# A change to a kernel

A Trainium2 kernel in Tile. Each change is traced through the code before it is run; then its result is given, and at the end why.

## The inputs

From the reference program:

~~~python
kernel_name = 'mk_sandwich_d1_jaxref_r4_4ece8e'
~~~

The reference program's inputs, by name, type and shape:

~~~text
L0_attn_x: float32 [16, 512, 256]
L0_attn_in_proj_w: float32 [1288, 256]
L0_attn_conv_w: float32 [768, 4]
L0_attn_conv_b: float32 [768]
L0_attn_dt_bias: float32 [8]
L0_attn_A_log: float32 [8]
L0_attn_D: float32 [8]
L0_attn_norm_w: float32 [512]
L0_attn_out_proj_w: float32 [256, 512]
L0_ffn_W1: float32 [1024, 256]
L0_ffn_b1: float32 [1024]
L0_ffn_W2: float32 [256, 1024]
L0_ffn_b2: float32 [256]
~~~

## The kernel

This version passes the check below.

~~~python
from contextlib import ExitStack
import concourse.bass as bass
import concourse.tile as tile
from concourse import mybir
from concourse.masks import make_identity
from concourse._compat import with_exitstack
F32 = mybir.dt.float32
BF16 = mybir.dt.bfloat16
AF = mybir.ActivationFunctionType
ALU = mybir.AluOpType
AX = mybir.AxisListType
PSUM = bass.MemoryType.PSUM
P = 128
L = 512
NC = L // P
DM = 256
DI = 512
NST = 128
NH = 8
HD = 64
CONV = DI + 2 * NST
NCV = CONV // P
DPROJ = 2 * DI + 2 * NST + NH
ZD = DI + NH
ZH = ZD // 2
FF = 1024
NF = FF // P
EPS = 1e-5
ATANH = [1.0 / k for k in (17, 15, 13, 11, 9, 7, 5, 3)]
@with_exitstack
def mamba_ffn_kernel(
    ctx: ExitStack,
    tc: tile.TileContext,
    x: bass.AP,
    w_in: bass.AP,
    conv_w: bass.AP,
    conv_b: bass.AP,
    dt_bias: bass.AP,
    a_log: bass.AP,
    d_skip: bass.AP,
    norm_w: bass.AP,
    w_out: bass.AP,
    w1: bass.AP,
    b1: bass.AP,
    w2: bass.AP,
    b2: bass.AP,
    out: bass.AP,
):
    nc = tc.nc
    NB = x.shape[0]
    const = ctx.enter_context(tc.tile_pool(name="const", bufs=1))
    io = ctx.enter_context(tc.tile_pool(name="io", bufs=3))
    sa = ctx.enter_context(tc.tile_pool(name="sa", bufs=2))
    three = ctx.enter_context(tc.tile_pool(name="three", bufs=3))
    one = ctx.enter_context(tc.tile_pool(name="one", bufs=1))
    big = ctx.enter_context(tc.tile_pool(name="big", bufs=4))
    sb = ctx.enter_context(tc.tile_pool(name="sb", bufs=2))
    small = ctx.enter_context(tc.tile_pool(name="small", bufs=3))
    dram = ctx.enter_context(tc.tile_pool(name="dram", bufs=2, space=bass.MemoryType.DRAM))
    ps_a = ctx.enter_context(tc.tile_pool(name="ps_a", bufs=4, space=PSUM))
    ps_tr = ctx.enter_context(tc.tile_pool(name="ps_tr", bufs=2, space=PSUM))
    ps_c = ctx.enter_context(tc.tile_pool(name="ps_c", bufs=2, space=PSUM))
    xin = {}
    def load_x(b):
        xt = io.tile([P, NC, DM], F32, tag="xin", name=f"xin_{b}")
        nc.sync.dma_start(xt, x[b].rearrange("(c p) d -> p c d", p=P))
        xin[b] = xt
    load_x(0)
    ident = const.tile([P, P], F32)
    make_identity(nc, ident)
    ones = const.tile([P, P], F32)
    nc.gpsimd.memset(ones, 1.0)
    incl = const.tile([P, P], F32)
    nc.gpsimd.affine_select(
        out=incl, in_=ones, compare_op=ALU.is_ge, fill=0.0, base=0,
        pattern=[[1, P]], channel_multiplier=-1,
    )
    after = const.tile([P, P], F32)
    nc.gpsimd.affine_select(
        out=after, in_=ones, compare_op=ALU.is_gt, fill=0.0, base=0,
        pattern=[[-1, P]], channel_multiplier=1,
    )
    rhs_e = const.tile([P, NC, NH, P], BF16)
    lhs_e = const.tile([P, NC, P], BF16)
    def exponent_constants():
        nc.gpsimd.affine_select(
            out=rhs_e[:, 0], in_=rhs_e[:, 0], compare_op=ALU.is_ge, fill=-1e30, base=126,
            pattern=[[0, NH], [1, P]], channel_multiplier=-2,
        )
        yield 1.0
        for j in range(3):
            nc.gpsimd.affine_select(
                out=rhs_e[:, 0], in_=rhs_e[:, 0], compare_op=ALU.not_equal, fill=-1.0, base=-j,
                pattern=[[-3, NH], [0, P]], channel_multiplier=1,
            )
            yield 1.0
        for j in range(2):
            nc.gpsimd.affine_select(
                out=lhs_e, in_=lhs_e, compare_op=ALU.not_equal, fill=1.0, base=126 - j,
                pattern=[[0, NC], [1, P]], channel_multiplier=-2,
            )
            yield 1.0
        nc.gpsimd.memset(lhs_e[0:27], 1.0)
        for c in range(1, NC):
            nc.gpsimd.tensor_copy(rhs_e[:, c], rhs_e[:, 0])
            yield 1.0
    mhalf = const.tile([P, NC], F32)
    nc.gpsimd.memset(mhalf, -0.5)
    win_sb = const.tile([P, 2, DPROJ], F32)
    win_v = w_in.rearrange("(k p) n -> p k n", p=P)
    nc.sync.dma_start(win_sb[:, :, ZD:], win_v[:, :, DI : DI + CONV])
    cw_sb = const.tile([P, NCV, 4], F32)
    nc.scalar.dma_start(cw_sb, conv_w)
    cb_sb = const.tile([P, NCV], F32)
    nc.scalar.dma_start(cb_sb, conv_b)
    nc.sync.dma_start(win_sb[:, :, 0 : ZH - NH], win_v[:, :, 0 : ZH - NH])
    nc.sync.dma_start(win_sb[:, :, ZH - NH : ZH], win_v[:, :, DI + CONV :])
    nc.sync.dma_start(win_sb[:, :, ZH:ZD], win_v[:, :, ZH - NH : DI])
    for b in range(1, min(3, NB)):
        load_x(b)
    dtb = const.tile([P, NH], F32)
    nc.scalar.dma_start(dtb, dt_bias.partition_broadcast(P))
    alog = const.tile([P, NH], F32)
    nc.scalar.dma_start(alog, a_log.partition_broadcast(P))
    dsk = const.tile([P, NH], F32)
    nc.scalar.dma_start(dsk, d_skip.partition_broadcast(P))
    nw_sb = const.tile([P, DI // P], F32)
    nc.scalar.dma_start(nw_sb, norm_w)
    b1_sb = const.tile([P, NF], F32)
    nc.scalar.dma_start(b1_sb, b1)
    b2_sb = const.tile([P, DM], F32)
    nc.scalar.dma_start(b2_sb, b2.partition_broadcast(P))
    wo_sb = const.tile([P, DI // P, DM], F32)
    nc.sync.dma_start(wo_sb, w_out.rearrange("(k p) n -> p k n", p=P))
    w1_in = one.tile([P, NF, L], F32, tag="hT", name="w1_in")
    w1_sb = w1_in[:, 0 : 2 * FF // L, :].rearrange("p f t -> p (f t)").rearrange(
        "p (k n) -> p k n", k=2
    )
    nc.sync.dma_start(w1_sb, w1.rearrange("(k p) n -> p k n", p=P))
    w1_bf = const.tile([P, 2, FF], BF16)
    w2_sb = const.tile([P, NF, DM], F32)
    nc.sync.dma_start(w2_sb, w2.rearrange("(k p) n -> p k n", p=P))
    negA = const.tile([P, NH], F32)
    nc.scalar.activation(negA, alog, AF.Exp)
    nc.vector.tensor_scalar_mul(negA, negA, -1.0)
    def fold_norm():
        for k in range(DI // P):
            nc.vector.tensor_scalar_mul(wo_sb[:, k, :], wo_sb[:, k, :], nw_sb[:, k : k + 1])
    def ternary(w, low, dst, n):
        part = small.tile([P, 1], F32, tag="tpart", name=f"tpart_{n}")
        nc.vector.tensor_reduce(part, w, AX.XY, ALU.add, apply_absolute_value=True)
        yield 1.0
        tot = ps_tr.tile([P, 512], F32, tag="tr", name=f"ttot_{n}")
        nc.tensor.matmul(tot[:, 0:1], ones, part, start=True, stop=True)
        half = small.tile([P, 1], F32, tag="thalf", name=f"thalf_{n}")
        nc.vector.tensor_scalar(half, tot[:, 0:1], 1.0 / (DM * FF), 1e-8, ALU.mult, ALU.max)
        nc.vector.tensor_scalar_mul(half, half, 0.5)
        nhalf = small.tile([P, 1], F32, tag="tnhalf", name=f"tnhalf_{n}")
        nc.vector.tensor_scalar_mul(nhalf, half, -1.0)
        yield 1.0
        flat, to = w.rearrange("p k n -> p (k n)"), dst.rearrange("p k n -> p (k n)")
        for j in range(4):
            at = slice(j * 512, (j + 1) * 512)
            nc.vector.tensor_scalar(low[:, j, :], flat[:, at], nhalf, None, ALU.is_lt)
            nc.vector.scalar_tensor_tensor(
                to[:, at], flat[:, at], half, low[:, j, :], ALU.is_gt, ALU.subtract
            )
            yield 1.0
    def weights():
        fold_norm()
        yield 1.0
        yield from ternary(w1_sb, w1_in[:, 4:8, :], w1_bf, 1)
        yield from ternary(w2_sb, w1_in[:, 0:4, :], w2_sb, 2)
    class Norm:
        def __init__(self, src, name):
            self.src = src
            self.st = small.tile([P, NC, 6], F32, tag="st", name=f"st_{name}")
            self.mv = small.tile([P, NC, 2], F32, tag="mv", name=f"mv_{name}")
            self.rs = small.tile([P, NC], F32, tag="rs", name=f"rs_{name}")
        def stats(self, *chunks):
            for c in chunks:
                nc.vector.bn_stats(self.st[:, c, :], self.src[:, c, :])
                nc.vector.bn_aggr(self.mv[:, c, :], self.st[:, c, :])
        def scale(self, lo, hi):
            nc.vector.tensor_scalar_add(self.rs[:, lo:hi], self.mv[:, lo:hi, 1], EPS)
            nc.gpsimd.tensor_tensor(
                self.rs[:, lo:hi], self.rs[:, lo:hi], mhalf[:, lo:hi], ALU.pow
            )
        def apply(self, dst, *chunks):
            for c in chunks:
                nc.vector.tensor_scalar(
                    dst[:, c, :], self.src[:, c, :], self.mv[:, c, 0:1], self.rs[:, c : c + 1],
                    ALU.subtract, ALU.mult,
                )
    def transposed(dst, src, name):
        for k in range(2):
            pt = ps_tr.tile([P, 512], F32, tag="tr", name=f"pt_{name}_{k}")
            for c in range(NC):
                nc.tensor.transpose(
                    pt[:, c * P : (c + 1) * P], src[:, c, k * P : (k + 1) * P], ident
                )
            nc.scalar.copy(dst[:, k, :], pt)
    def heads(t):
        return t.rearrange("p (h d) -> p h d", h=NH)
    def stage_a(b):
        x1, x1T = normed.pop(b)
        xbc = sa.tile([P, NCV, L], F32, tag="xbc", name=f"xbc_{b}")
        zs = three.tile([P, NC, DI], F32, tag="zs", name=f"zs_{b}")
        dt = sa.tile([P, NC, NH], F32, tag="dt", name=f"dt_{b}")
        seqs[b] = dict(x1=x1, dt=dt, xbc=xbc, zs=zs)
        late = []
        halves = [(m, q) for m in range(NC) for q in range(2)]
        for m in range(NCV):
            pm = ps_a.tile([P, L], F32, tag="a", name=f"pm_{b}_{m}")
            for k in range(2):
                nc.tensor.matmul(
                    pm, win_sb[:, k, ZD + m * P : ZD + (m + 1) * P], x1T[:, k, :],
                    start=(k == 0), stop=(k == 1),
                )
            cv = sb.tile([P, L], F32, tag="cv", name=f"cv_{b}_{m}", bufs=3)
            nc.scalar.activation(cv, pm, AF.Copy, scale=cw_sb[:, m, 3:4])
            for j in range(1, 4):
                nc.vector.scalar_tensor_tensor(
                    cv[:, j:], pm[:, 0 : L - j], cw_sb[:, m, 3 - j : 4 - j], cv[:, j:],
                    ALU.mult, ALU.add,
                )
            while late:
                late.pop()()
            yield 1.7
            for zm, q in [halves.pop(0) for _ in range(1 + (m % 3 == 0))]:
                pz = ps_a.tile([P, L], F32, tag="a", name=f"pz_{b}_{zm}_{q}")
                for k in range(2):
                    nc.tensor.matmul(
                        pz[:, 0:ZH], x1T[:, k, zm * P : (zm + 1) * P],
                        win_sb[:, k, q * ZH : (q + 1) * ZH],
                        start=(k == 0), stop=(k == 1),
                    )
                if q == 0:
                    nc.scalar.activation(zs[:, zm, 0 : ZH - NH], pz[:, 0 : ZH - NH], AF.Silu)
                    nc.scalar.copy(dt[:, zm, :], pz[:, ZH - NH : ZH])
                else:
                    nc.scalar.activation(zs[:, zm, ZH - NH :], pz[:, 0:ZH], AF.Silu)
                yield 0.87
            if m == NCV - 1:
                neg = small.tile([P, NC * NH], F32, tag="sp_n", name=f"sp_n_{b}")
                df = dt.rearrange("p c h -> p (c h)")
                nc.vector.tensor_tensor(
                    dt, dt, dtb.unsqueeze(1).to_broadcast([P, NC, NH]), ALU.add
                )
                nc.vector.scalar_tensor_tensor(neg, df, -1.0, df, ALU.mult, ALU.min)
                nc.vector.tensor_scalar_min(neg, neg, -1e-7)
                sil = small.tile([P, NC * NH], F32, tag="sp_s", name=f"sp_s_{b}")
                seqs[b].update(neg=neg, sil=sil)
                late.append(lambda: nc.scalar.activation(sil, neg, AF.Silu))
            late.append(
                lambda m=m, cv=cv: nc.scalar.activation(
                    xbc[:, m, :], cv, AF.Silu, bias=cb_sb[:, m : m + 1]
                )
            )
        while late:
            late.pop(0)()
    def stage_a0(b):
        norm = Norm(xin[b], f"a{b}")
        norm.stats(0, 1)
        yield 0.2
        norm.stats(2, 3)
        norm.scale(0, NC)
        yield 0.2
        rs = norm.rs
        off = small.tile([P, NC], F32, tag="off", name=f"off_{b}")
        nc.vector.scalar_tensor_tensor(off, norm.mv[:, :, 0], -1.0, rs, ALU.mult, ALU.mult)
        yield 0.2
        x1 = three.tile([P, NC, DM], F32, tag="x1", name=f"x1_{b}")
        for c in range(NC):
            nc.scalar.activation(
                x1[:, c, :], xin[b][:, c, :], AF.Identity,
                bias=off[:, c : c + 1], scale=rs[:, c : c + 1],
            )
        yield 0.4
        x1T = one.tile([P, 2, L], F32, tag="x1T", name=f"x1T_{b}")
        transposed(x1T, x1, f"a{b}")
        normed[b] = x1, x1T
        yield 0.9
    def stage_a2(b):
        W = NC * NH
        dt, neg, sil = seqs[b]["dt"], seqs[b].pop("neg"), seqs[b].pop("sil")
        df = dt.rearrange("p c h -> p (c h)")
        z = small.tile([P, W], F32, tag="sp_z", name=f"sp_z_{b}")
        nc.vector.scalar_tensor_tensor(z, neg, 2.0, sil, ALU.mult, ALU.subtract)
        nc.vector.reciprocal(z, z)
        nc.vector.tensor_mul(z, z, sil)
        e = small.tile([P, W], F32, tag="sp_e", name=f"sp_e_{b}")
        nc.vector.tensor_mul(e, z, z)
        acc = small.tile([P, W], F32, tag="sp_a", name=f"sp_a_{b}")
        nc.vector.tensor_scalar_mul(acc, e, ATANH[0])
        for k in ATANH[1:]:
            nc.vector.scalar_tensor_tensor(acc, acc, k, e, ALU.add, ALU.mult)
        nc.vector.scalar_tensor_tensor(acc, acc, 1.0, z, ALU.add, ALU.mult)
        nc.vector.tensor_scalar_max(df, df, 0.0)
        nc.vector.scalar_tensor_tensor(df, acc, 2.0, df, ALU.mult, ALU.add)
        a = small.tile([P, NC, NH], F32, tag="a", name=f"a_{b}")
        nc.vector.tensor_tensor(a, dt, negA.unsqueeze(1).to_broadcast([P, NC, NH]), ALU.mult)
        yield 0.5
        sums_of(b, a)
        yield 0.5
    def stage_b0(b):
        s = seqs[b]
        s["dec"] = small.tile([P, 3, NC, NH], F32, tag="dec", name=f"dec_{b}")
        nc.scalar.activation(
            s["dec"].rearrange("p i c h -> p (i c h)"), s["sums"].rearrange("p i w -> p (i w)"),
            AF.Exp,
        )
        yield 0.1
    def sums_of(b, a):
        W = NC * NH
        af = a.rearrange("p c h -> p (c h)")
        pd = ps_tr.tile([P, 512], F32, tag="tr", name=f"pd_{b}")
        for i, tri in enumerate((incl, after, ones)):
            nc.tensor.matmul(pd[:, i * W : (i + 1) * W], tri, af, start=True, stop=True)
        nc.tensor.matmul(pd[0:W, 3 * W : 3 * W + P], af, incl, start=True, stop=True)
        sums = small.tile([P, 3, W], F32, tag="sums", name=f"sums_{b}")
        nc.vector.tensor_copy(sums.rearrange("p i w -> p (i w)"), pd[:, 0 : 3 * W])
        cum = pd[0:W, 3 * W : 3 * W + P]
        cp = small.tile([W, 3, P], BF16, tag="cp", name=f"cp_{b}", bufs=1)
        rest = small.tile([W, P], F32, tag="cr", name=f"cr_{b}", bufs=1)
        nc.vector.tensor_copy(cp[:, 0, :], cum)
        nc.vector.tensor_sub(rest, cum, cp[:, 0, :])
        nc.vector.tensor_copy(cp[:, 1, :], rest)
        nc.vector.tensor_sub(cp[:, 2, :], rest, cp[:, 1, :])
        away = dram.tile([NC, NH, 3, P], BF16, tag="away", name=f"away_{b}")
        nc.sync.dma_start(away.rearrange("c h j t -> (c h) j t"), cp)
        nc.sync.dma_start(
            lhs_e[0:24], away.rearrange("c h j t -> (h j) c t")
        )
        nc.sync.dma_start(
            rhs_e[24:27].rearrange("j c h t -> j (c h) t"),
            away.rearrange("c h j t -> j (c h) t"),
        )
        seqs[b]["sums"] = sums
    def stage_b1(b, lo, hi):
        mts = seqs[b].setdefault("mts", [])
        for c in range(lo, hi):
            n = f"{b}_{c}"
            mt = big.tile([P, NH, P], F32, tag="mt", name=f"mt_{n}")
            for q in range(2):
                hs = slice(4 * q, 4 * q + 4)
                pe = ps_a.tile([P, 512], F32, tag="a", name=f"pe_{n}_{q}")
                nc.tensor.matmul(
                    pe, lhs_e[:, c, :], rhs_e[:, c, hs, :].rearrange("p h t -> p (h t)"),
                    start=True, stop=True,
                )
                nc.scalar.activation(mt[:, hs, :].rearrange("p h t -> p (h t)"), pe, AF.Exp)
                yield 0.25
            mts.append(mt)
    def stage_b2(b):
        s = seqs[b]
        dt, xbc, zs, dec, mts = s["dt"], s["xbc"], s["zs"], s["dec"], s["mts"]
        def over_d(t):
            return t.unsqueeze(2).to_broadcast([P, NH, HD])
        ss = small.tile([P, NC], F32, tag="ss", name=f"ss_{b}")
        def prepare(c):
            n = f"{b}_{c}"
            tok = slice(c * P, (c + 1) * P)
            px = ps_a.tile([P, 512], F32, tag="a", name=f"px_{n}")
            for m in range(4):
                nc.tensor.transpose(px[:, m * P : (m + 1) * P], xbc[:, m, tok], ident)
            xdt = sb.tile([P, DI], F32, tag="xdt", name=f"xdt_{n}")
            nc.vector.tensor_tensor(heads(xdt), heads(px), over_d(dt[:, c, :]), ALU.mult)
            xd = sb.tile([P, DI], F32, tag="xd", name=f"xd_{n}")
            nc.vector.tensor_tensor(heads(xd), heads(px), over_d(dsk), ALU.mult)
            pg = ps_tr.tile([P, 512], F32, tag="tr", name=f"pg_{n}")
            nc.tensor.matmul(pg[:, 0:P], xbc[:, 4, tok], xbc[:, 5, tok], start=True, stop=True)
            nc.tensor.transpose(pg[:, P : 2 * P], xbc[:, 4, tok], ident)
            cbt = sb.tile([P, P], F32, tag="cbt", name=f"cbt_{n}")
            nc.vector.tensor_tensor(cbt, pg[:, 0:P], incl, ALU.mult)
            bT = xend = None
            if c < NC - 1:
                bT = sb.tile([P, P], F32, tag="bT", name=f"bT_{n}")
                nc.vector.tensor_copy(bT, pg[:, P : 2 * P])
                xend = sb.tile([P, DI], F32, tag="xend", name=f"xend_{n}")
                nc.gpsimd.tensor_tensor(
                    heads(xend), heads(xdt), over_d(dec[:, 1, c, :]), ALU.mult
                )
            nc.vector.scalar_tensor_tensor(
                mts[c], mts[c], 1.0, cbt.unsqueeze(1).to_broadcast([P, NH, P]), ALU.min, ALU.mult
            )
            return xdt, xd, bT, xend
        state = None
        ready = prepare(0)
        yield 0.8
        ready_1 = prepare(1)
        yield 0.8
        for c in range(NC):
            n = f"{b}_{c}"
            tok = slice(c * P, (c + 1) * P)
            xdt, xd, bT, xend = ready
            if c < NC - 1:
                pst = ps_a.tile([P, DI], F32, tag="a", name=f"pst_{n}")
                nc.tensor.matmul(pst, bT, xend, start=True, stop=True)
                nstate = sb.tile([P, DI], F32, tag="state", name=f"state_{n}")
                if c == 0:
                    nc.vector.tensor_copy(nstate, pst)
                else:
                    nc.gpsimd.tensor_tensor(
                        heads(nstate), heads(state), over_d(dec[:, 2, c, :]), ALU.mult
                    )
                    nc.vector.tensor_tensor(nstate, pst, nstate, ALU.add)
                yield 0.9
            py = ps_a.tile([P, DI], F32, tag="a", name=f"py_{n}")
            for h in range(NH):
                nc.tensor.matmul(
                    py[:, h * HD : (h + 1) * HD], mts[c][:, h, :], xdt[:, h * HD : (h + 1) * HD],
                    start=True, stop=True,
                )
            y = sb.tile([P, DI], F32, tag="yt", name=f"y_{n}")
            nc.vector.tensor_tensor(y, py, xd, ALU.add)
            yield 1.7
            ready = ready_1
            if c + 2 < NC:
                ready_1 = prepare(c + 2)
                yield 0.8
            if c > 0:
                pi = ps_a.tile([P, DI], F32, tag="a", name=f"pi_{n}")
                nc.tensor.matmul(pi, xbc[:, 5, tok], state, start=True, stop=True)
                yi = one.tile([P, DI], F32, tag="yi", name=f"yi_{n}")
                nc.vector.tensor_tensor(heads(yi), heads(pi), over_d(dec[:, 0, c, :]), ALU.mult)
                nc.vector.tensor_tensor(y, y, yi, ALU.add)
            nc.gpsimd.tensor_tensor(zs[:, c, :], y, zs[:, c, :], ALU.mult)
            if c < NC - 1:
                nc.scalar.activation(y, zs[:, c, :], AF.Square, accum_out=ss[:, c : c + 1])
                state = nstate
            if c > 0:
                yield 0.9
        def close(y=y):
            nc.scalar.activation(y, zs[:, NC - 1, :], AF.Square, accum_out=ss[:, NC - 1 :])
            s["rms"] = small.tile([P, NC], F32, tag="rms", name=f"rms_{b}")
            nc.vector.tensor_scalar(s["rms"], ss, 1.0 / DI, EPS, ALU.mult, ALU.add)
            nc.gpsimd.tensor_tensor(s["rms"], s["rms"], mhalf, ALU.pow)
        s["close"] = close
    def stage_c1(b):
        s = seqs[b]
        g, x1 = s["zs"], s["x1"]
        att = one.tile([P, NC, DM], F32, tag="att", name=f"att_{b}")
        gTs = {}
        def turned(c):
            pt = ps_tr.tile([P, 512], F32, tag="tr", name=f"pgt_{b}_{c}")
            for k in range(4):
                nc.tensor.transpose(
                    pt[:, k * P : (k + 1) * P], g[:, c, k * P : (k + 1) * P], ident
                )
            gTs[c] = sb.tile([P, 4, P], F32, tag="gT", name=f"gT_{b}_{c}")
            nc.scalar.copy(gTs[c].rearrange("p k t -> p (k t)"), pt)
        turned(0)
        yield 0.45
        turned(1)
        yield 0.45
        s.pop("close")()
        rms = s["rms"]
        x2 = one.tile([P, NC, DM], F32, tag="x2", name=f"x2_{b}")
        x3 = one.tile([P, NC, DM], F32, tag="att", name=f"x3_{b}")
        norm_c, norm_f = Norm(att, f"c{b}"), Norm(x2, f"f{b}")
        def second_stream(lo, hi):
            norm_c.apply(x2, *range(lo, hi))
            nc.gpsimd.tensor_tensor(x2[:, lo:hi], x2[:, lo:hi], xin[b][:, lo:hi], ALU.add)
        def third_stream(lo, hi):
            norm_f.stats(*range(lo, hi))
            norm_f.scale(lo, hi)
        for c in range(NC):
            gT = gTs.pop(c)
            po = ps_c.tile([P, L], F32, tag="c", name=f"po_{b}_{c}")
            for k in range(4):
                nc.tensor.matmul(
                    po[:, 0:DM], gT[:, k, :], wo_sb[:, k, :], start=(k == 0), stop=(k == 3)
                )
            nc.vector.scalar_tensor_tensor(
                att[:, c, :], po[:, 0:DM], rms[:, c : c + 1], x1[:, c, :], ALU.mult, ALU.add
            )
            norm_c.stats(c)
            if c % 2 == 1:
                norm_c.scale(c - 1, c + 1)
            if c == 2:
                second_stream(0, 2)
            if c == 3:
                third_stream(0, 2)
            yield 1.7
            if c + 2 < NC:
                turned(c + 2)
                yield 0.45
        second_stream(2, 4)
        if b + 3 < NB:
            load_x(b + 3)
        norm_f.apply(x3, 0, 1)
        yield 2.0
        third_stream(2, 4)
        yield 2.0
        norm_f.apply(x3, 2, 3)
        yield 1.6
        rests = one.tile([P, 2, L], F32, tag="o", name=f"rests_{b}")
        x3p = one.tile([P, 3, 2, L], BF16, tag="x3p", name=f"x3p_{b}")
        for k in range(2):
            pt = ps_tr.tile([P, 512], F32, tag="tr", name=f"pt_f{b}_{k}")
            for c in range(NC):
                nc.tensor.transpose(
                    pt[:, c * P : (c + 1) * P], x3[:, c, k * P : (k + 1) * P], ident
                )
            nc.scalar.copy(x3p[:, 0, k, :], pt)
            nc.vector.tensor_sub(rests[:, k, :], pt, x3p[:, 0, k, :])
            yield 0.45
        for k in range(2):
            nc.scalar.copy(x3p[:, 1, k, :], rests[:, k, :])
            nc.gpsimd.tensor_sub(x3p[:, 2, k, :], rests[:, k, :], x3p[:, 1, k, :])
        s.update(x2=x2, x3p=x3p)
    def stage_c2(b):
        s = seqs.pop(b)
        x2, x3p = s["x2"], s["x3p"]
        hT = one.tile([P, NF, L], F32, tag="hT", name=f"hT_{b}")
        def passes(ph, f, lo, hi):
            for j in range(lo, hi):
                for k in range(2):
                    nc.tensor.matmul(
                        ph, w1_bf[:, k, f * P : (f + 1) * P], x3p[:, j, k, :],
                        start=(j == 0 and k == 0), stop=(j == 2 and k == 1),
                    )
        def bent(ph, f):
            nc.scalar.activation(hT[:, f, :], ph, AF.Gelu, bias=b1_sb[:, f : f + 1])
        phs = [ps_c.tile([P, L], F32, tag="c", name=f"ph_{b}_{f}") for f in range(2)]
        for f in range(2):
            passes(phs[f], f, 0, 2)
            yield 0.86
        for f in range(2):
            passes(phs[f], f, 2, 3)
            bent(phs[f], f)
            yield 0.44
        for f in range(2, NF):
            ph = ps_c.tile([P, L], F32, tag="c", name=f"ph_{b}_{f}")
            passes(ph, f, 0, 3)
            bent(ph, f)
            yield 1.3
        o = one.tile([P, NC, DM], F32, tag="o", name=f"o_{b}")
        norm_o = Norm(o, f"o{b}")
        def finish(lo, hi):
            norm_o.apply(o, *range(lo, hi))
            nc.gpsimd.tensor_tensor(o[:, lo:hi], o[:, lo:hi], x2[:, lo:hi], ALU.add)
            nc.sync.dma_start(
                out[b].rearrange("(c p) d -> p c d", p=P)[:, lo:hi], o[:, lo:hi]
            )
        for c in range(NC):
            pf = ps_c.tile([P, L], F32, tag="c", name=f"pf_{b}_{c}")
            for f in range(NF):
                nc.tensor.matmul(
                    pf[:, 0:DM], hT[:, f, c * P : (c + 1) * P], w2_sb[:, f, :],
                    start=(f == 0), stop=(f == NF - 1),
                )
                if f % 2 == 1 and f < NF - 1:
                    yield 0.86
            nc.vector.tensor_tensor(o[:, c, :], pf[:, 0:DM], b2_sb, ALU.add)
            norm_o.stats(c)
            if c % 2 == 1:
                norm_o.scale(c - 1, c + 1)
            if c == 2:
                finish(0, 2)
            yield 0.86
        endings.append(lambda: finish(2, 4))
    def chain(*stages):
        for st in stages:
            yield from st
    def interleave(*streams):
        live = [[g, w, lo, hi, 0.0] for g, w, lo, hi in streams]
        while live:
            at = [lo + (hi - lo) * done / w for _, w, lo, hi, done in live]
            i = at.index(min(at))
            step = next(live[i][0], None)
            if step is None:
                live.pop(i)
            else:
                live[i][4] += step
    def ending():
        while endings:
            endings.pop()()
        yield 0.1
    seqs = {}
    normed = {}
    endings = []
    A0_WORK, A_WORK, A2_WORK, B1_WORK, B2_WORK = 1.9, 17.2, 1.0, 1.0, 15.5
    C1_WORK, C2_WORK = 15.8, 24.2
    ordered = {
        mybir.EngineType.PE, mybir.EngineType.Activation, mybir.EngineType.Pool,
        mybir.EngineType.DVE,
    }
    with tc.manual_schedule(engines=ordered):
        nc.vector.memset(rhs_e[:, 0], 0.0)
        nc.vector.memset(lhs_e, 0.0)
        interleave(
            (chain(stage_a0(0), stage_a(0)), A0_WORK + A_WORK, 0.0, 1.0),
            (exponent_constants(), 9.0, 0.15, 0.9),
            *([(stage_a0(1), A0_WORK, 0.6, 1.0)] if NB > 1 else []),
        )
        interleave(
            (chain(stage_a2(0), stage_b0(0)), A2_WORK + 0.1, 0.0, 0.3),
            *([(stage_a(1), A_WORK, 0.0, 1.0)] if NB > 1 else []),
            (stage_b1(0, 0, 2), B1_WORK, 0.6, 0.95),
        )
        for i in range(NB + 1):
            first, second = [(ending(), 0.1, 0.08, 0.1)], []
            if i < NB:
                first.append((stage_b1(i, 2, NC), B1_WORK, 0.0, 0.2))
            if 0 < i < NB - 1:
                first.append((stage_a(i + 1), A_WORK, 0.0, 1.0))
            if i > 0:
                first.append((stage_c1(i - 1), C1_WORK, 0.0, 0.95))
                second.append((stage_c2(i - 1), C2_WORK, 0.04, 1.0))
            else:
                second.append((weights(), 13.0, 0.0, 0.9))
            if i < NB:
                second.append((stage_b2(i), B2_WORK, 0.0, 0.9))
            if i + 1 < NB:
                second.append((stage_a2(i + 1), A2_WORK, 0.15, 0.5))
                second.append((stage_b0(i + 1), 0.1, 0.6, 0.61))
                second.append((stage_b1(i + 1, 0, 2), B1_WORK, 0.75, 0.95))
            if i + 2 < NB:
                second.append((stage_a0(i + 2), A0_WORK, 0.5, 0.95))
            interleave(*first)
            interleave(*second)
        for _ in ending():
            pass
def kernel(
    L0_attn_x, L0_attn_in_proj_w, L0_attn_conv_w, L0_attn_conv_b, L0_attn_dt_bias, L0_attn_A_log,
    L0_attn_D, L0_attn_norm_w, L0_attn_out_proj_w, L0_ffn_W1, L0_ffn_b1, L0_ffn_W2, L0_ffn_b2,
):
    import numpy as np
    import concourse.bacc as bacc
    from concourse.bass_utils import run_bass_kernel_spmd
    def columns(v):
        return np.asarray(v).reshape(-1, P).T
    laid_out = {
        "x": L0_attn_x,
        "w_in": np.asarray(L0_attn_in_proj_w).T,
        "conv_w": np.asarray(L0_attn_conv_w).reshape(NCV, P, 4).transpose(1, 0, 2),
        "conv_b": columns(L0_attn_conv_b),
        "dt_bias": L0_attn_dt_bias,
        "a_log": L0_attn_A_log,
        "d_skip": L0_attn_D,
        "norm_w": columns(L0_attn_norm_w),
        "w_out": np.asarray(L0_attn_out_proj_w).T,
        "w1": np.asarray(L0_ffn_W1).T,
        "b1": columns(L0_ffn_b1),
        "w2": np.asarray(L0_ffn_W2).T,
        "b2": L0_ffn_b2,
    }
    nc = bacc.Bacc("TRN2", target_bir_lowering=False, num_devices=1)
    arrays, args = {}, []
    for name, v in laid_out.items():
        v = np.ascontiguousarray(v)
        arrays[f"in_{name}"] = v
        args.append(
            nc.dram_tensor(f"in_{name}", v.shape, mybir.dt.from_np(v.dtype), kind="ExternalInput").ap()
        )
    shape = arrays["in_x"].shape
    args.append(nc.dram_tensor("out_0", shape, F32, kind="ExternalOutput").ap())
    with tile.TileContext(nc) as tc:
        mamba_ffn_kernel(tc, *args)
    r = run_bass_kernel_spmd(nc, [arrays], core_ids=[0])
    return r.results[0]["out_0"]
~~~

## The check

Each version is built for the chip and then run in the instruction-level simulator with its race detector on. The run must end, and the outputs must be finite and agree with the reference within bounds. A version can fail by a data race, a semaphore race, a deadlock, NaN or inf, wrong values, a read of memory that it has not written, or a refusal by the build. The simulator fills memory that was never written with NaN and refuses most reads of bytes that still belong to an earlier tile. Tile gives a tile its slot at its first write; tiles of one tag take their slots in the order in which the code first writes them, while other ready work may be reordered; a deadlock over slots is found when the kernel is built.

## Change 1, to the kernel above

~~~diff
--- before.py
+++ after.py
@@ -143,34 +143,43 @@
     negA = const.tile([P, NH], F32)
     nc.scalar.activation(negA, alog, AF.Exp)
     nc.vector.tensor_scalar_mul(negA, negA, -1.0)
-    def fold_norm():
+    x3p_0 = one.tile([P, 3, 2, L], BF16, tag="x3p", name="low_2")
+    ternaries = {
+        1: (w1_sb, w1_in[:, 4:8, :].rearrange("p f t -> p (f t)"), w1_bf),
+        2: (w2_sb, x3p_0.rearrange("p j k t -> p (j k t)")[:, 0 : 4 * L], w2_sb),
+    }
+    halves = {}
+    def scales():
         for k in range(DI // P):
-            nc.vector.tensor_scalar_mul(wo_sb[:, k, :], wo_sb[:, k, :], nw_sb[:, k : k + 1])
-    def ternary(w, low, dst, n):
-        part = small.tile([P, 1], F32, tag="tpart", name=f"tpart_{n}")
-        nc.vector.tensor_reduce(part, w, AX.XY, ALU.add, apply_absolute_value=True)
-        yield 1.0
-        tot = ps_tr.tile([P, 512], F32, tag="tr", name=f"ttot_{n}")
-        nc.tensor.matmul(tot[:, 0:1], ones, part, start=True, stop=True)
-        half = small.tile([P, 1], F32, tag="thalf", name=f"thalf_{n}")
-        nc.vector.tensor_scalar(half, tot[:, 0:1], 1.0 / (DM * FF), 1e-8, ALU.mult, ALU.max)
-        nc.vector.tensor_scalar_mul(half, half, 0.5)
-        nhalf = small.tile([P, 1], F32, tag="tnhalf", name=f"tnhalf_{n}")
-        nc.vector.tensor_scalar_mul(nhalf, half, -1.0)
-        yield 1.0
+            nc.scalar.activation(
+                wo_sb[:, k, :], wo_sb[:, k, :], AF.Copy, scale=nw_sb[:, k : k + 1]
+            )
+        for n, (w, low, _) in ternaries.items():
+            part = small.tile([P, 1], F32, tag="tpart", name=f"tpart_{n}")
+            nc.vector.tensor_reduce(part, w, AX.XY, ALU.add, apply_absolute_value=True)
+            yield 1.0
+            tot = ps_tr.tile([P, 512], F32, tag="tr", name=f"ttot_{n}")
+            nc.tensor.matmul(tot[:, 0:1], ones, part, start=True, stop=True)
+            half = const.tile([P, 1], F32, name=f"thalf_{n}")
+            nc.vector.tensor_scalar(half, tot[:, 0:1], 1.0 / (DM * FF), 1e-8, ALU.mult, ALU.max)
+            nc.vector.tensor_scalar_mul(half, half, 0.5)
+            nhalf = const.tile([P, 1], F32, name=f"tnhalf_{n}")
+            nc.vector.tensor_scalar_mul(nhalf, half, -1.0)
+            flat = w.rearrange("p k n -> p (k n)")
+            for j in range(4):
+                at = slice(j * 512, (j + 1) * 512)
+                nc.gpsimd.tensor_scalar(low[:, at], flat[:, at], nhalf, None, ALU.is_lt)
+            halves[n] = half
+            yield 1.0
+    def ternary(n):
+        w, low, dst = ternaries[n]
         flat, to = w.rearrange("p k n -> p (k n)"), dst.rearrange("p k n -> p (k n)")
         for j in range(4):
             at = slice(j * 512, (j + 1) * 512)
-            nc.vector.tensor_scalar(low[:, j, :], flat[:, at], nhalf, None, ALU.is_lt)
             nc.vector.scalar_tensor_tensor(
-                to[:, at], flat[:, at], half, low[:, j, :], ALU.is_gt, ALU.subtract
+                to[:, at], flat[:, at], halves[n], low[:, at], ALU.is_gt, ALU.subtract
             )
             yield 1.0
-    def weights():
-        fold_norm()
-        yield 1.0
-        yield from ternary(w1_sb, w1_in[:, 4:8, :], w1_bf, 1)
-        yield from ternary(w2_sb, w1_in[:, 0:4, :], w2_sb, 2)
     class Norm:
         def __init__(self, src, name):
             self.src = src
@@ -456,7 +465,13 @@
         yield 0.45
         s.pop("close")()
         rms = s["rms"]
-        x2 = one.tile([P, NC, DM], F32, tag="x2", name=f"x2_{b}")
+        last = b == NB - 1
+        if last:
+            x2 = io.tile([P, NC, DM], F32, tag="xin", name=f"x2_{b}")
+            rests = io.tile([P, NC, DM], F32, tag="xin", name=f"rests_{b}")
+            rests = rests.rearrange("p c d -> p (c d)").rearrange("p (k t) -> p k t", k=2)
+        else:
+            x2 = one.tile([P, NC, DM], F32, tag="x2", name=f"x2_{b}")
         x3 = one.tile([P, NC, DM], F32, tag="att", name=f"x3_{b}")
         norm_c, norm_f = Norm(att, f"c{b}"), Norm(x2, f"f{b}")
         def second_stream(lo, hi):
@@ -467,7 +482,10 @@
             norm_f.scale(lo, hi)
         for c in range(NC):
             gT = gTs.pop(c)
-            po = ps_c.tile([P, L], F32, tag="c", name=f"po_{b}_{c}")
+            if last:
+                po = ps_a.tile([P, L], F32, tag="a", name=f"po_{b}_{c}")
+            else:
+                po = ps_c.tile([P, L], F32, tag="c", name=f"po_{b}_{c}")
             for k in range(4):
                 nc.tensor.matmul(
                     po[:, 0:DM], gT[:, k, :], wo_sb[:, k, :], start=(k == 0), stop=(k == 3)
@@ -482,7 +500,7 @@
                 second_stream(0, 2)
             if c == 3:
                 third_stream(0, 2)
-            yield 1.7
+            yield 1.3
             if c + 2 < NC:
                 turned(c + 2)
                 yield 0.45
@@ -490,12 +508,13 @@
         if b + 3 < NB:
             load_x(b + 3)
         norm_f.apply(x3, 0, 1)
-        yield 2.0
+        yield 3.0
         third_stream(2, 4)
-        yield 2.0
+        yield 2.6
         norm_f.apply(x3, 2, 3)
-        yield 1.6
-        rests = one.tile([P, 2, L], F32, tag="o", name=f"rests_{b}")
+        yield 2.6
+        if not last:
+            rests = one.tile([P, 2, L], F32, tag="o", name=f"rests_{b}")
         x3p = one.tile([P, 3, 2, L], BF16, tag="x3p", name=f"x3p_{b}")
         for k in range(2):
             pt = ps_tr.tile([P, 512], F32, tag="tr", name=f"pt_f{b}_{k}")
@@ -555,12 +574,18 @@
                     yield 0.86
             nc.vector.tensor_tensor(o[:, c, :], pf[:, 0:DM], b2_sb, ALU.add)
             norm_o.stats(c)
+            if b == NB - 1:
+                norm_o.scale(c, c + 1)
+                finish(c, c + 1)
+                yield 0.86
+                continue
             if c % 2 == 1:
                 norm_o.scale(c - 1, c + 1)
             if c == 2:
                 finish(0, 2)
             yield 0.86
-        endings.append(lambda: finish(2, 4))
+        if b < NB - 1:
+            endings.append(lambda: finish(2, 4))
     def chain(*stages):
         for st in stages:
             yield from st
@@ -581,8 +606,8 @@
     seqs = {}
     normed = {}
     endings = []
-    A0_WORK, A_WORK, A2_WORK, B1_WORK, B2_WORK = 1.9, 17.2, 1.0, 1.0, 15.5
-    C1_WORK, C2_WORK = 15.8, 24.2
+    A0_WORK, A_WORK, A2_WORK, B1_WORK, B2_WORK = 1.9, 17.2, 1.0, 0.5, 15.5
+    C1_WORK, C2_WORK = 16.1, 24.2
     ordered = {
         mybir.EngineType.PE, mybir.EngineType.Activation, mybir.EngineType.Pool,
         mybir.EngineType.DVE,
@@ -593,36 +618,44 @@
         interleave(
             (chain(stage_a0(0), stage_a(0)), A0_WORK + A_WORK, 0.0, 1.0),
             (exponent_constants(), 9.0, 0.15, 0.9),
-            *([(stage_a0(1), A0_WORK, 0.6, 1.0)] if NB > 1 else []),
+            (stage_a0(1), A0_WORK, 0.4, 0.85),
         )
         interleave(
-            (chain(stage_a2(0), stage_b0(0)), A2_WORK + 0.1, 0.0, 0.3),
-            *([(stage_a(1), A_WORK, 0.0, 1.0)] if NB > 1 else []),
-            (stage_b1(0, 0, 2), B1_WORK, 0.6, 0.95),
-        )
-        for i in range(NB + 1):
-            first, second = [(ending(), 0.1, 0.08, 0.1)], []
-            if i < NB:
-                first.append((stage_b1(i, 2, NC), B1_WORK, 0.0, 0.2))
-            if 0 < i < NB - 1:
-                first.append((stage_a(i + 1), A_WORK, 0.0, 1.0))
+            (stage_a2(0), A2_WORK, 0.0, 0.6),
+            (scales(), 4.0, 0.35, 0.9),
+            (chain(stage_a(1), stage_b0(0), stage_b1(0, 0, NC)), A_WORK + 2.1, 0.0, 1.0),
+        )
+        for i in range(NB - 1):
             if i > 0:
-                first.append((stage_c1(i - 1), C1_WORK, 0.0, 0.95))
+                interleave(
+                    (ending(), 0.1, 0.08, 0.1),
+                    *([(ternary(2), 4.0, 0.1, 0.7)] if i == 1 else []),
+                    (stage_a(i + 1), A_WORK, 0.0, 1.0),
+                    (stage_c1(i - 1), C1_WORK, 0.0, 0.97),
+                )
+            second = [
+                (stage_b2(i), B2_WORK, 0.0, 0.9),
+                (stage_a2(i + 1), A2_WORK, 0.15, 0.5),
+                (stage_b0(i + 1), 0.1, 0.5, 0.51),
+                (stage_b1(i + 1, 0, 2), 2 * B1_WORK, 0.68, 0.8),
+                (stage_b1(i + 1, 2, 3), B1_WORK, 0.86, 0.9),
+                (stage_b1(i + 1, 3, 4), B1_WORK, 0.95, 0.99),
+            ]
+            if i > 0:
                 second.append((stage_c2(i - 1), C2_WORK, 0.04, 1.0))
             else:
-                second.append((weights(), 13.0, 0.0, 0.9))
-            if i < NB:
-                second.append((stage_b2(i), B2_WORK, 0.0, 0.9))
-            if i + 1 < NB:
-                second.append((stage_a2(i + 1), A2_WORK, 0.15, 0.5))
-                second.append((stage_b0(i + 1), 0.1, 0.6, 0.61))
-                second.append((stage_b1(i + 1, 0, 2), B1_WORK, 0.75, 0.95))
+                second.append((ternary(1), 4.0, 0.1, 0.5))
             if i + 2 < NB:
                 second.append((stage_a0(i + 2), A0_WORK, 0.5, 0.95))
-            interleave(*first)
             interleave(*second)
-        for _ in ending():
-            pass
+        interleave(
+            (ending(), 0.1, 0.05, 0.06),
+            (stage_c1(NB - 2), C1_WORK, 0.0, 0.33),
+            (stage_b2(NB - 1), B2_WORK, 0.0, 0.62),
+            (stage_c2(NB - 2), C2_WORK, 0.34, 0.97),
+            (stage_c1(NB - 1), C1_WORK, 0.63, 1.0),
+        )
+        interleave((ending(), 0.1, 0.05, 0.06), (stage_c2(NB - 1), C2_WORK, 0.0, 1.0))
 def kernel(
     L0_attn_x, L0_attn_in_proj_w, L0_attn_conv_w, L0_attn_conv_b, L0_attn_dt_bias, L0_attn_A_log,
     L0_attn_D, L0_attn_norm_w, L0_attn_out_proj_w, L0_ffn_W1, L0_ffn_b1, L0_ffn_W2, L0_ffn_b2,
~~~

### Trace

1. The hunks, in order.
- `fold_norm`/`ternary`/`weights` become `scales` and `ternary(n)`. New tile `low_2` (pool `one`, tag `x3p`), `half`/`nhalf` moved to `const`, the folding moved to ScalarE, the `is_lt` test moved to GpSimd.
- `stage_c1`: for the last sequence `x2` and `rests` come from `io` tag `xin`, and `po` from `ps_a` tag `a`. Yields change.
- `stage_c2`: the last sequence finishes per chunk.
- Work constants change: `B1_WORK` 0.5, `C1_WORK` 16.1.
- Schedule: `stage_a0(1)` moves from 0.6–1.0 to 0.4–0.85. The second interleave, the loop and the tail are rebuilt.

2. Operands of `scales`. `AF.Copy` with a `[P,1]` scale has the same form as the `cv` activation, in place in SBUF. `nc.gpsimd.tensor_scalar(low[:, at], flat[:, at], nhalf, None, ALU.is_lt)` has only SBUF operands; the PSUM value `tot` is read by VectorE. The result 0 or 1 is exact in BF16. `low` for n=1 is `w1_in[:, 4:8]`, 4·512 = 2048 columns. For n=2 it is columns 0:2048 of 3·2·512 = 3072. `scales` writes both before either `ternary` reads them. Bounds and writers hold.

3. Do both `half` tiles share a `const` slot? They carry distinct names and no tag. The printed lines do not show whether the default tag follows the given name or the variable. If it followed the variable, `thalf_2` would want the slot of `thalf_1` before `ternary(1)` reads it. This stays an open risk and is not relied on.

4. `low_2` against `x3p_0`, one slot. In the round i=1, `ternary(2)` steps at 0.1, 0.25, 0.4 and 0.55. `stage_c1(0)` reaches `x3p` after 0.9 + 5.2 + 0.9 + 8.2 = 15.2 units, at 0.97·15.2/16.1 = 0.916. The readers come first in every queue. Closed.

5. Last `x2` and `rests` in `xin`, three slots. Once `xin_{NB-1}` holds one, the others belonged to `xin_{NB-3}` and `xin_{NB-2}`. The last read of `xin_{NB-2}` is in `stage_c1(NB-2)`, range 0–0.33, and `stage_c1(NB-1)` starts at 0.63. 4·256 = 1024 reshapes to 2·512. Closed.

6. Tail order. `stage_c1(NB-2)` totals 15.2 + 0.9 = 16.1, so its last step falls at 0.33, before `stage_c2(NB-2)` at 0.34. `stage_b2` totals 15.4, so `s["close"]` is set at 0.616, before 0.63. Does `close` of NB-2 write a `yt` tile whose slot has gone? It runs at 0.33·0.9/16.1 = 0.018; `y` of the next sequence starts at 0.62·2.5/15.5 = 0.1. The last `x3p` write is at 0.63 + 0.37·15.2/16.1 = 0.979, and the readers of the older one end near 0.61. Closed.

7. The first interleave, tag `x1T` in pool `one`, bufs=1. `stage_a(0)` reads `x1T_0` in every `pm` and `pz` matmul; `stage_a0(1)` writes `x1T_1` by `nc.scalar.copy(dst[:, k, :], pt)`. The chain weight is 1.9 + 17.2 = 19.1. Work done when each tag `a` tile is emitted:
- m=0: `pm` 1.9, `pz` 3.6 and 4.47
- m=1: `pm` 5.34, `pz` 7.04
- m=2: `pm` 7.91, `pz` 9.61
- m=3: `pm` 10.48, `pz` 12.18 and 13.05
- m=4: `pm` 13.92, `pz` 15.62
- m=5: `pm` 16.49, `pz` 18.19

8. Where does the copy to `x1T_1` fall? `stage_a0(1)` yields 0.2 + 0.2 + 0.2 + 0.4 = 1.0 before it. Old position: 0.6 + 0.4·1.0/1.9 = 0.8105, chain work 15.48. New position: 0.4 + 0.45·1.0/1.9 = 0.6368, chain work 12.16. In both, the ScalarE copy precedes matmuls that still read `x1T_0`, so it must wait for those matmuls. Whether that wait ends depends on whether TensorE can reach them without ScalarE.

9. Old version, to settle the disagreement with a passing kernel. After the copy come `pz` 15.62, `pm` 16.49 and `pz` 18.19: three tiles of tag `a`, and `ps_a` has bufs=4. All earlier `a` tiles have their ScalarE readers ahead of the copy, and the VectorE taps need only `cv` values made ahead of it. TensorE therefore gets three banks, finishes with `x1T_0`, and the copy goes on. The two `pt` transposes use the two `ps_tr` slots. This agrees with its passing.

10. New version. After the copy come `pz` 12.18, `pz` 13.05, `pm_0_4`, `pz` 15.62, `pm_0_5` and `pz` 18.19: six tiles on four slots. The first four take all four banks. `pm_0_5` is the fifth and needs the bank of `pz` 12.18. That bank is released only after its reader, a ScalarE activation (`AF.Silu` into `zs`, or `nc.scalar.copy` into `dt`), which is traced after the copy to `x1T_1`.

11. Can ScalarE pass the copy? `ordered` includes `mybir.EngineType.Activation`, and `manual_schedule(engines=ordered)` fixes that engine's order; the Trainium skill page "PSUM — Partial Sum Buffer" also states that ScalarE's queue is strict FIFO. Can TensorE pass `pm_0_5`? It too is in `ordered`, and `pz` 18.19 also reads `x1T_0`. Could another slot free first? `pz` 13.05, `pm_0_4` and `pz` 15.62 each have a ScalarE reader behind the copy as well. The cycle is: copy to `x1T_1` → release of `x1T_0` → `pm_0_5` matmul → bank of tag `a` → ScalarE read → copy to `x1T_1`.

12. Is it a near tie? 0.6368 against 12.18/19.1 = 0.6377 is close. With the tie turned the other way, five tiles remain and the last `pz` still lacks a bank. Rounding does not change the result.

13. Later `x1T` writes: `stage_a0(i + 2)` runs in the second interleave, after `stage_a(i + 1)` has been traced entirely. No similar overlap.

14. Weighing. The slot cycle of steps 10–12 is independent of data and timing and sits in the first interleave, so it should be met as the build places slots. The `const` tag question of step 3 would, if real, end in the same class. The remaining moves close. The forecast is a deadlock over slots.

Verdict before the run: it deadlocks (chance of passing: 5 in 100).

### Result

The version deadlocked.

~~~text
DeadlockException: Deadlock detected!
Tile xin_3_922 (needed by I-923, InstDMACopy from kernel.py::66) is waiting for a slot of tag 'xin' of pool 'io' (bufs=3); all of that tag's slots are held by xin_0_90, xin_1_116, xin_2_118.
Tile x1T_1_274 (needed by I-280, InstTensorCopy from kernel.py::211) is waiting for a slot of tag 'x1T' of pool 'one' (bufs=1); all of that tag's slots are held by x1T_0_167.
Tile pm_0_5_314 (needed by I-315, InstMatmult from kernel.py::225) is waiting for a slot of tag 'a' of pool 'ps_a' (bufs=4); all of that tag's slots are held by pm_0_4_298, pz_0_2_0_287, pz_0_2_1_294, pz_0_3_0_309.
If the tiles on a line above must be live at the same time, raise bufs= for their tag or give some of them another tag.
  line 693, in kernel: with tile.TileContext(nc) as tc:
~~~

## Trying a fix

Step 10 found this fault: x1T_1_274 is the ScalarE copy waiting behind x1T_0_167, and pm_0_5_314 is the fifth tag a tile, behind pz_0_2_0_287, pz_0_2_1_294, pm_0_4_298 and pz_0_3_0_309. The window of stage_a0(1), 0.4 to 0.85, set it off.

~~~diff
--- before.py
+++ after.py
@@ -619,5 +619,5 @@
             (chain(stage_a0(0), stage_a(0)), A0_WORK + A_WORK, 0.0, 1.0),
             (exponent_constants(), 9.0, 0.15, 0.9),
-            (stage_a0(1), A0_WORK, 0.4, 0.85),
+            (stage_a0(1), A0_WORK, 0.6, 1.0),
         )
         interleave(
~~~

The copy moves back to 0.8105, chain work 15.48, so three tag a tiles follow it on four slots, as in the passing kernel. The xin_3_922 line should go too, since that load only waits for xin_0_90 to be used up. The default tag of the two half tiles in const and the untested GpSimd comparison in scales remain risks; the rebuilt rounds and tail recount without a slot cycle. Chance of passing: 82 in 100.

The patched version passed the check.

The pass confirms that the old window ends the slot cycle and that the rest of the change builds and agrees with the reference; the patched version was not run on a chip. It cures the fault, but gives up the earlier start of `stage_a0(1)`, statistics and `x1` included, although only the copies into `x1T` had to come later. Splitting the stage there would keep the earlier start of the rest. The pass also clears the two risks named in the forecast.

## Why change 1 failed

An engine in `ordered` issues its work in trace order, so a tile may not wait for a slot whose release is traced, on that engine, behind work that waits for the tile. The rule comes from `manual_schedule(engines=ordered)` and the slot lines of the message. Before the change, the tag `a` tiles still to come after the copy into `x1T_1` fitted `ps_a` without any of them having to give its slot back.

On a chip. The build stops while the instructions are being ordered, so no program exists and nothing reaches a chip.

The trace in hindsight. The cause was reached. Steps 7, 8 and 10 decided it, and the message names the holders and the fifth tile that step 10 predicts.

In step 6, 0.979 is where the last sequence's `x3p` is first written, and 0.61 is where the yield after f = 7 ends. The last passes that read the older `x3p` are traced earlier, at work 1.72 + 0.88 + 5·1.3 = 9.1, which is 0.34 + 0.63·9.1/24.2 = 0.577. The order holds either way.

Step 3 left the tag default open. The patched version keeps those `const` lines, so its pass shows that they do not block it. The moves of steps 4 to 6 stand in it too. The turned tie of step 12 was not run.

To carry over. When a change moves a stage's start in a hand-ordered interleave, place each write that must wait for a slot among the steps that still read the older tile there. Then, up to the last of those readers, count for each tag the tiles that the readers' engine must fill and whose release is traced behind that write on the write's engine. If they outnumber the tag's slots, the order can close into a cycle.
